# A change to a kernel

A Trainium2 kernel in raw Bass for eight cores. Each change is traced through the code before it is run; then its result is given, and at the end why.

## The inputs

From the reference program:

~~~python
kernel_name = 'mk_decoder_preln_d2_seqx_r2_6e9c13'
~~~

The reference program's inputs, by name, type and shape, before any split over the cores:

~~~text
x: float32 [8, 100, 512]
ctx_768: float32 [8, 722, 384]
L0_attn_time_decay: float32 [512]
L0_attn_time_first: float32 [512]
L0_attn_w_tk: float32 [512, 512]
L0_attn_w_tv: float32 [512, 512]
L0_attn_w_tr: float32 [512, 512]
L0_attn_w_ck: float32 [512, 2048]
L0_attn_w_cv: float32 [2048, 512]
L0_attn_w_cr: float32 [512, 512]
L0_attn_ln1_g: float32 [512]
L0_attn_ln1_b: float32 [512]
L0_attn_ln2_g: float32 [512]
L0_attn_ln2_b: float32 [512]
L0_attn_mix_k: float32 [1, 1, 512]
L0_attn_mix_v: float32 [1, 1, 512]
L0_attn_mix_r: float32 [1, 1, 512]
L0_attn_cmix_k: float32 [1, 1, 512]
L0_attn_cmix_r: float32 [1, 1, 512]
L0_xattn_Wq: float32 [512, 512]
L0_xattn_bq: float32 [512]
L0_xattn_Wk: float32 [384, 512]
L0_xattn_bk: float32 [512]
L0_xattn_Wv: float32 [384, 512]
L0_xattn_bv: float32 [512]
L0_xattn_Wo: float32 [512, 512]
L0_xattn_bo: float32 [512]
L0_ffn_centroids: float32 [8, 512]
L0_ffn_W1: float32 [8, 512, 2048]
L0_ffn_b1: float32 [8, 2048]
L0_ffn_W2: float32 [8, 2048, 512]
L0_ffn_b2: float32 [8, 512]
L1_attn_weight_q: float32 [512, 512]
L1_attn_weight_k: float32 [512, 512]
L1_attn_weight_v: float32 [512, 512]
L1_attn_theta: float32 [512]
L1_xattn_Wq: float32 [512, 1024]
L1_xattn_Wk: float32 [384, 1024]
L1_xattn_Wv: float32 [384, 1024]
L1_xattn_Wo: float32 [1024, 512]
L1_xattn_bo: float32 [512]
L1_ffn_qweights: int32 [6, 512, 512]
L1_ffn_scales: float32 [6, 512, 32]
L1_ffn_biases: float32 [6, 512]
L1_ffn_lora_a: float32 [6, 32, 512]
L1_ffn_lora_b: float32 [6, 512, 32]
L1_ffn_ln_gamma: float32 [3, 512]
L1_ffn_ln_beta: float32 [3, 512]
~~~

## The kernel

This version passes the check below. Parts that the changes do not touch are left out, as marked.

~~~python
from contextlib import ExitStack
import concourse.bass as bass
from concourse import mybir
from concourse.alu_op_type import AluOpType as ALU
F32, F32R, I32 = mybir.dt.float32, mybir.dt.float32r, mybir.dt.int32
ACT = mybir.ActivationFunctionType
AX = mybir.AxisListType
CORES = 8
P = 128
B, S, C = 8, 100, 512
KC = C // P
NKV, CKV = 722, 384
# ... lines 13 to 20 left out
NJ = FF // C
# ... lines 22 to 35 left out
def mlp_order(experts):
    n, lag = experts * NJ, 2 if experts == 1 else 3
    order = [(0, s) for s in range(lag)]
    for s in range(n):
        if s + lag < n:
            order.append((0, s + lag))
        order.append((1, s))
    return order
def stream():
    blocks = [("w", n) for n in ("w_tk", "w_tv", "w_tr")] + [("kv", "Wk"), ("kv", "Wv")]
# ... lines 46 to 49 left out
    blocks += [("kv", "xWk0"), ("w", "rq"), ("w", "rk"), ("w", "rv")]
    blocks += [("kv", "xWk1"), ("kv", "xWv0"), ("kv", "xWv1")]
# ... lines 52 to 56 left out
AT = {b: i for i, b in enumerate(STREAM)}
def places():
    at = [b % RING for b in range(len(STREAM))]
    after = [b - RING for b in range(len(STREAM))]
    mlp = [AT["w", ("L0", second, s)] for second, s in mlp_order(1)]
    cr, wq, wo = (AT["w", n] for n in ("w_cr", "Wq", "Wo"))
    owners = [AT["w", "w_tk"], AT["w", "w_tv"], AT["w", "w_tr"], AT["kv", "Wk"], mlp[0], mlp[1], cr, mlp[2], mlp[3], mlp[4],
              mlp[5], mlp[6], AT["kv", "Wv"], mlp[7], wq, wo]
    for b, owner in enumerate(owners, RING):
        after[b] = owner
# ... lines 67 to 80 left out
        self.eng, self.sem, self.n = eng, sem, 0
# ... lines 82 to 86 left out
class Core:
    def __init__(self, nc, ctx, d):
        self.nc, self.d, self.ctx = nc, d, ctx
        self.sems = {}
        self.ps = ctx.enter_context(nc.psum_tensor("ps", [P, 8, 512], F32))
# ... lines 92 to 103 left out
        self.xt = sb("xt", [P, KC, S])
# ... lines 105 to 128 left out
    def sem(self, name):
        if name not in self.sems:
            self.sems[name] = self.ctx.enter_context(self.nc.semaphore(name))
        return self.sems[name]
# ... lines 133 to 138 left out
    def load_block(self, sp, b):
# ... lines 140 to 142 left out
        sem, d = self.load[PLACE[b]], self.d
        if kind == "w":
            sp.dma_start(self.slot(b), d["w"][d["w_at"][what]].rearrange("p (k n) -> p k n", n=C)).then_inc(sem, 16)
        elif kind == "kv":
            sp.dma_start(self.slot(b)[:, 0:KX], d["kv"][d["kv_at"][what]].rearrange("p (k n) -> p k n", n=C)).then_inc(sem, 16)
# ... lines 148 to 168 left out
def keep_warm(m, pe, bank, n):
    for _ in range(n):
        pe.matmul(m.ps[:, bank, 0:P], m.ident[:, :], m.ident[:, :], start=True, stop=True)
def to_channels(m, pe, src, bank, chunks=KC):
    for k in range(chunks):
        last = pe.transpose(m.ps[:, bank, k * S:(k + 1) * S], src[:, k * P:(k + 1) * P], m.ident[0:S, 0:S])
    return last
def turned(m, bank, chunks=KC):
    return m.ps[:, bank, 0:chunks * S].rearrange("p (k s) -> p k s", s=S)
def linear_channels(m, pe, b, src, bank):
    m.wait_block(pe, b)
    for c in range(KC):
        for k in range(KC):
            last = pe.matmul(m.ps[:, bank, c * S:(c + 1) * S], m.slot(b)[:, k, c * P:(c + 1) * P], src[:, k, :],
                             start=k == 0, stop=k == KC - 1)
    return last
def linear_tokens(m, pe, b, src, bank, start=True, stop=True):
    m.wait_block(pe, b)
    for k in range(KC):
        last = pe.matmul(m.ps[0:S, bank, :], src[:, k, :], m.slot(b)[:, k, :], start=start and k == 0, stop=stop and k == KC - 1)
# ... lines 189 to 196 left out
class TimeMix:
# ... lines 198 to 205 left out
    def tensor(self, pe, beside):
        m = self.m
        pe.wait_ge(m.sem("const_load"), 16)
        keep_warm(m, pe, 7, 8)
        pe.wait_ge(m.sem("tm_norm"), 1)
        to_channels(m, pe, m.xn, 3).then_inc(m.sem("tm_turn"), 1)
        keep_warm(m, pe, 7, 12)
        for i, b in enumerate(self.blocks):
            if i == 2:
                beside()
            pe.wait_ge(m.sem("tm_mixed"), KC * (i + 1))
            linear_channels(m, pe, b, self.a[:, i], i).then_inc(m.sem("tm_mm"), 1)
# ... lines 218 to 223 left out
    def scalar(self, act, beside):
        m = self.m
        beside(0)
        act.wait_ge(m.sem("tm_k"), 1)
        for c in range(KC):
            act.activation(self.a[:, 0, c], self.k[:, c], ACT.Identity, bias=m.col("time_first", c)
                           ).then_inc(m.sem("tm_first"), 1)
        act.wait_ge(m.sem("wkv_diff"), 1)
        act.activation(self.t[:, :, :, :], self.t[:, :, :, :], ACT.Exp).then_inc(m.sem("wkv_exp"), 1)
        act.wait_ge(m.sem("tm_mm"), 2)
        act.activation(self.v[:, :, :], turned(m, 1), ACT.Copy).then_inc(m.sem("tm_v"), 1)
        beside(1)
        act.wait_ge(m.sem("wkv_diff"), 2)
        act.activation(self.qq[:, :, :], self.qq[:, :, :], ACT.Ln).then_inc(m.sem("wkv_exp"), 1)
        beside(2)
        act.wait_ge(m.sem("wkv_diff"), 3)
        act.activation(self.t[:, :, :, :], self.t[:, :, :, :], ACT.Exp).then_inc(m.sem("wkv_exp"), 1)
        act.wait_ge(m.sem("tm_mm"), 3)
        act.activation(self.r[:, :, :], turned(m, 2), ACT.Exp, scale=-1.0).then_inc(m.sem("tm_v"), 1)
        beside(3)
        act.wait_ge(m.sem("wkv_diff"), 4)
        act.activation(self.f[:, :, :, :], self.f[:, :, :, :], ACT.Exp).then_inc(m.sem("wkv_exp"), 1)
        beside(4)
    def vector(self, dve, own):
# ... lines 248 to 265 left out
        dve.tensor_copy(k_[:, :, :], turned(m, 0)).then_inc(m.sem("tm_k"), 1)
# ... lines 267 to 320 left out
class WideMLP:
    A_BANK, T_BANK, Y_BANK = 0, 2, 4
    def __init__(self, m, name, experts, pairs, bufs, relu, plain=None):
# ... lines 324 to 327 left out
        self.lag = 2 if relu else 3
# ... lines 329 to 334 left out
    def sem(self, n):
        return self.m.sem(f"{self.name}_{n}")
# ... lines 337 to 346 left out
    def high(self, act, i, part=slice(0, KC)):
# ... lines 348 to 352 left out
        ins = act.activation(self.pair(i)[:, 0, part], m.slot(self.raw[i])[:, part], ACT.Copy)
# ... lines 354 to 360 left out
    def product(self, pe, bank, src, i, start, stop):
        if i < self.whole:
            return linear_tokens(self.m, pe, self.raw[i], self.plain, bank, start, stop)
# ... lines 364 to 367 left out
        if i == 0:
            return self.first_product(pe, bank, src, w)
        for k in range(KC):
            for a, b in ((0, 0), (1, 0), (0, 1)):
                last = pe.matmul(self.m.ps[0:S, bank, :], src[:, a, k, :], w[:, b, k, :], start=start and k == 0 and a == b,
                                 stop=stop and k == KC - 1 and b == 1)
        return last
    def first_product(self, pe, bank, src, w):
        pe.wait_ge(self.sem("x_high"), 1)
        for a, b in ((0, 0), (0, 1), (1, 0)):
# ... lines 378 to 381 left out
            for k in range(KC):
                last = pe.matmul(self.m.ps[0:S, bank, :], src[:, a, k, :], w[:, b, k, :], start=k == 0 and a == b,
                                 stop=k == KC - 1 and a == 1)
        return last
    def tensor(self, pe, beside):
        m, n = self.m, self.n
        for s in range(-2, n + self.lag - 2):
            if s + 2 < n:
                t = s + 2
                if t >= 2:
                    pe.wait_ge(self.sem("evac"), t - 1)
                self.product(pe, self.A_BANK + t % 2, m.xp, self.index[0, t], True, True).then_inc(self.sem("a_mm"), 1)
            if 0 <= s + 1 < n:
                t = s + 1
                pe.wait_ge(self.sem("evac"), t + 1)
                if t >= 2:
                    pe.wait_ge(self.sem("hb"), t - 1)
                to_channels(m, pe, self.hs[:, t % 2], self.T_BANK + t % 2).then_inc(self.sem("turn"), 1)
            beside(s)
            b = s - self.lag + 2
            if b >= 0:
                e, j = divmod(b, NJ)
                pe.wait_ge(self.sem("h_low"), b + 1)
                if j == 0 and e >= 2:
                    pe.wait_ge(self.sem("y"), e - 1)
                self.product(pe, self.Y_BANK + e % 2, self.hp[:, b % 2], self.index[1, b], j == 0, j == NJ - 1
                             ).then_inc(self.sem("b_mm"), 1)
    def evac(self, act, t):
# ... lines 410 to 413 left out
        act.activation(self.hs[:, t % 2], m.ps[0:S, self.A_BANK + t % 2, :], ACT.Relu if self.relu else ACT.Copy
                       ).then_inc(self.sem("evac"), 1)
    def activate(self, act, t):
# ... lines 417 to 419 left out
        if self.relu:
            act.wait_ge(self.sem("turn"), t + 1)
            act.activation(self.hb[:, t % 2], turned(m, self.T_BANK + t % 2), ACT.Square).then_inc(self.sem("hb"), 1)
# ... lines 423 to 427 left out
    def round(self, act, t):
# ... lines 429 to 431 left out
        if t in self.fast:
            ins = act.activation(self.hp[:, t % 2, 0], self.hidden(t), ACT.Copy)
# ... lines 434 to 442 left out
    def scalar(self, act):
        n = self.n
        blocks = len(self.order)
        done = PAIRS
        for s in range(-2, n):
            if s >= -1 and s not in (0, 1) and done < blocks:
                self.high(act, done)
                done += 1
            if s >= 0 and s not in self.fast:
                self.round(act, s)
            if s + 2 < n:
                self.evac(act, s + 2)
            if s >= -1 and done < blocks:
                self.high(act, done)
                done += 1
            if 0 <= s + 1 < n:
                self.activate(act, s + 1)
    def vector(self, dve, finish, beside):
# ... lines 461 to 463 left out
        def bias(t):
# ... lines 465 to 467 left out
            dve.tensor_tensor(self.hb[:, t % 2], turned(m, self.T_BANK + t % 2), spread(m.col("b1", t * KC, KC)),
# ... lines 469 to 495 left out
def split_tokens_scalar(m, act, src, ready, name):
    act.wait_ge(*ready)
    act.activation(m.xp[:, 0], src, ACT.Copy).then_inc(m.sem(f"{name}_x_high"), 1)
# ... lines 499 to 502 left out
    def scalar(self, act, gate):
        self.high(act, 2)
        self.high(act, 3)
        self.evac(act, 0)
        self.high(act, 4)
        self.evac(act, 1)
        self.activate(act, 0)
        gate()
        self.evac(act, 2)
        self.high(act, 5)
        self.activate(act, 1)
        self.high(act, 6)
        self.evac(act, 3)
        self.activate(act, 2)
        self.high(act, 7)
        self.activate(act, 3)
# ... lines 519 to 540 left out
    def tensor(self, pe, ahead):
        m = self.m
        pe.wait_ge(m.sem("cm_norm"), 1)
        to_channels(m, pe, m.xn, 3).then_inc(m.sem("cm_turn"), 1)
        ahead(pe)
        def gate(s):
            if s != -1:
                return
            pe.wait_ge(m.sem("cm_mixed"), 2 * KC)
            linear_tokens(m, pe, self.cr, self.a[:, 2], self.GATE_BANK).then_inc(m.sem("cm_cr"), 1)
        pe.wait_ge(m.sem("cm_mixed"), KC)
        self.mlp.tensor(pe, gate)
    def scalar(self, act, ahead):
        m = self.m
        split_tokens_scalar(m, act, self.a[:, 1], (m.sem("cm_mixed"), KC), "L0")
        ahead()
        def gate():
            act.wait_ge(m.sem("cm_cr"), 1)
            act.wait_ge(m.sem("L0_x_low"), 1)
            act.activation(self.gate, m.ps[0:S, self.GATE_BANK, :], ACT.Exp, scale=-1.0).then_inc(m.sem("cm_exp"), 1)
        self.mlp.scalar(act, gate)
# ... lines 562 to 564 left out
        own(dve.tensor_tensor(m.x[:, :], m.x[:, :], m.u[:, :], ALU.add))
        dve.wait_ge(m.sem("cm_turn"), 1)
        for k in range(KC):
            own(dve.tensor_scalar(self.h[:, k, 1:], m.ps[:, 3, k * S:(k + 1) * S], m.col("ln2_g", k), m.col("ln2_b", k),
                                  ALU.mult, ALU.add))
        mix_tokens(m, dve, own, self.h, self.b[:, 0], [(self.a[:, 1 + i], n) for i, n in enumerate(("cmix_k", "cmix_r"))],
                   "cm_mixed")
        split_tokens_vector(m, dve, self.a[:, 1], "L0")
        def gate():
            dve.wait_ge(m.sem("cm_exp"), 1)
            own(dve.tensor_scalar(self.gate, self.gate, 1.0, None, ALU.add))
            own.settle()
            own(dve.reciprocal(self.gate, self.gate))
            own.settle()
        def finish(e):
            dve.wait_ge(m.sem("L0_b_mm"), NJ)
            own(dve.tensor_tensor(self.t[:, :], m.ps[0:S, WideMLP.Y_BANK, :], self.gate, ALU.mult))
            own.settle()
            own(dve.tensor_tensor(m.x[:, :], m.x[:, :], self.t[:, :], ALU.add))
            own.settle()
        self.mlp.vector(dve, finish, gate)
class KeysValues:
    def __init__(self, m, name, D, wk, wv, kt, vv, bias, banks, high=None):
        self.banks, self.highs = banks, high
        self.m, self.name, self.D, self.kt, self.vv, self.bias = m, name, D, kt, vv, bias
        self.w = wk + wv
        KG = 2 * KC
        self.groups = [("k", i, i, g) for i in range(len(wk)) for g in range(KG)]
        self.keys = len(self.groups)
        self.groups += [("v", i, len(wk) + i, r) for i in range(len(wv)) for r in range(KVC)]
        self.done = [max(g + 1 for g, group in enumerate(self.groups) if group[2] == b) for b in range(len(self.w))]
# ... lines 596 to 602 stand in the diff
        m = self.m
        m.wait_block(act, self.w[b])
        if b >= 2:
            act.wait_ge(m.sem(f"{self.name}_kv_mm"), self.done[b - 2])
        act.activation(self.highs[:, b % 2], m.slot(self.w[b])[:, 0:KX], ACT.Copy).then_inc(m.sem(f"{self.name}_w_high"), 1)
    def low(self, dve, b):
        m = self.m
        dve.wait_ge(m.sem(f"{self.name}_w_high"), b + 1)
        dve.tensor_tensor(m.ring_low[:, PLACE[self.w[b]], 0:KX], m.slot(self.w[b])[:, 0:KX], self.highs[:, b % 2].bitcast(F32),
                          ALU.subtract).then_inc(m.sem(f"{self.name}_w_low"), 1)
    def tensor(self, pe, lo, hi, chunks=(0, KX)):
        m = self.m
        if self.highs:
            pe.wait_ge(m.sem("ctx_low"), 2 * KX)
        else:
            pe.wait_ge(m.sem("ctx_load0"), 16)
# ... lines 619 to 627 stand in the diff
                passes = ((0, 0), (1, 0), (0, 1))
            else:
                m.wait_block(pe, self.w[b])
                if g >= KC:
                    pe.wait_ge(m.sem("ctx_load1"), 16)
                w, ctx = (m.slot(self.w[b]),), (m.ctx_t,)
                passes = ((0, 0),)
            for k in range(*chunks):
                for pw, pc in passes:
                    first, final = k == 0 and (pw, pc) == passes[0], k == KX - 1 and (pw, pc) == passes[-1]
                    if what == "k":
                        n, c = divmod(j, KC)
                        part = KPARTS[n]
                        last = pe.matmul(m.ps[:, bank, 0:part.stop - part.start], w[pw][:, k, c * P:(c + 1) * P], ctx[pc][:, k, part],
                                         start=first, stop=final)
                    else:
                        last = pe.matmul(m.ps[0:self.rows(j), bank, :], ctx[pc][:, k, j * P:j * P + self.rows(j)], w[pw][:, k, :],
                                         start=first, stop=final)
            if chunks[1] == KX:
                last.then_inc(m.sem(f"{self.name}_kv_mm"), 1)
    def scalar(self, act, lo, hi):
        m = self.m
# ... lines 650 to 656 stand in the diff
                to, of = self.kt[:, i * KC + c, part], m.ps[:, bank, 0:part.stop - part.start]
                if self.bias:
                    ins = act.activation(to, of, ACT.Identity, bias=m.col("bk", c))
                else:
                    ins = act.activation(to, of, ACT.Copy)
            else:
                if g == self.keys:
                    act.wait_ge(m.sem(f"{self.name}_pad"), 1)
                hs, n = C // self.D, self.rows(j)
                ins = act.activation(self.vv[0:n, j, i * hs:(i + 1) * hs, :],
                                     m.ps[0:n, bank, :].rearrange("p (h d) -> p h d", d=self.D), ACT.Copy)
            ins.then_inc(m.sem(f"{self.name}_kv"), 1)
    def vector_pad(self, dve):
        dve.memset(self.vv[:, KVC - 1], 0.0).then_inc(self.m.sem(f"{self.name}_pad"), 1)
class Attention:
    S_BANK, T_BANK, O_BANK, OUT_BANK = 0, 4, 7, 3
    N = H // 2
    TURNS = (slice(0, 5), slice(5, 10), slice(10, 2 * KVC))
    def __init__(self, m, name, D, kv, clip, bufs):
        self.m, self.name, self.D, self.kv, self.clip = m, name, D, kv, clip
        self.pr, self.pt, self.ot, self.qh = bufs
        self.slots = self.pr.shape[1]
        self.width = KPARTS[0].stop if clip else KH
        self.chunks = H * D // P
        self.early = 12 if clip else 14
    def sem(self, n):
        return self.m.sem(f"{self.name}_{n}")
    def head(self, p, j):
        return 4 * (p // 2) + p % 2 + 2 * j if self.clip else 2 * p + j
    def scores(self, j):
        b = self.S_BANK + 2 * j
# ... lines 688 to 699 left out
    def copied(self, p, b):
        if self.clip:
            return self.sem("pt_act"), 3 * p + b + 1
        return (self.sem("pt_dve"), p + 1) if b == 1 else (self.sem("pt_act"), 2 * p + b // 2 + 1)
    def ready(self):
        return self.sem("clip" if self.clip else "exp")
    def value_bank(self, p):
        last = p >= self.N - 2 if self.clip else p == self.N - 1
        return self.S_BANK if last else self.O_BANK
# ... lines 709 to 712 left out
    def tensor(self, pe, fill, project):
        m, D = self.m, self.D
        pe.wait_ge(m.sem("probs_pad"), 1)
        def score(p):
            c = p // 2 if self.clip else p
            pe.wait_ge(self.sem("q"), p + 1 if self.clip else p // KC + 1)
            if p >= 1:
                pe.wait_ge(self.sem("scores"), 2 * p)
            for n, part in enumerate((slice(0, self.width), slice(self.width, NKV))):
                for j in range(2):
                    rows = slice(j * P // 2, (j + 1) * P // 2)
                    last = pe.matmul(self.scores(j)[:, n, 0:part.stop - part.start], self.qh[rows, p, :], self.kv.kt[rows, c, part],
# ... lines 725 to 739 left out
        def out(p):
            for b in range(len(self.TURNS)):
                pe.wait_ge(*self.copied(p, b))
            if p == KC and not self.clip:
                pe.wait_ge(self.sem("half"), 1)
            at, c = (p % 2 * D, p // 2) if self.clip else (0, p % KC)
            for k in range(KVC):
                for j in range(2):
                    r = at + j * P // 2
                    last = pe.matmul(m.ps[r:r + D, self.value_bank(p), c * S:(c + 1) * S], self.kv.vv[:, k, self.head(p, j), :],
                                     self.pt[:, j * KVC + k, :], start=k == 0, stop=k == KVC - 1)
            last.then_inc(self.sem("o_mm"), 1)
        def values():
            pe.wait_ge(self.sem("kv"), len(self.kv.groups))
            pe.wait_ge(self.sem("pad"), 1)
        def spread_sums(n, lo, hi):
            pe.wait_ge(self.sem("rec"), n)
            if n == 1:
                pe.wait_ge(self.sem("scores"), H)
            else:
                pe.wait_ge(self.sem("spread"), -(-(self.chunks - 1) // KC))
            heads = P // D
            for c in range(lo, hi):
                for j in range(heads):
                    h = c * heads + j
                    last = pe.matmul(self.spread_at(c)[j * D:(j + 1) * D], m.rec[:, h:h + 1].to_broadcast([S, D]), m.ident[0:S, 0:S],
                                     start=True, stop=True)
            last.then_inc(self.sem("spread_mm"), 1)
        pe.wait_ge(self.sem("kv"), self.kv.keys)
        lag, N, most = (2 if self.clip else 1), self.N, self.chunks - 1
        if self.clip:
            fill(0)
        for i in range(N + lag - 1):
            if 1 <= i <= lag:
# ... lines 774 to 785 stand in the diff
        project(0, most - 1)
        spread_sums(2, most, most + 1)
        out(N - 1)
        project(most - 1, most + 1)
    def turned_bank(self, eng, p, b):
        part = self.TURNS[b]
        eng.wait_ge(self.sem("turn"), len(self.TURNS) * p + b + 1)
        return (self.pt[:, part, :].rearrange("p k s -> p (k s)"), self.m.ps[:, self.T_BANK + b, 0:(part.stop - part.start) * S])
    def scalar(self, act, extra=None):
        m = self.m
        def evac(p, b):
            to, of = self.turned_bank(act, p, b)
            act.activation(to, of, ACT.Copy).then_inc(self.sem("pt_act"), 1)
        def bounds(p):
            act.wait_ge(self.sem("scores"), 2 * p + 2)
            part = slice(self.slot(p, 0), self.slot(p, 0) + 2)
            act.activation(m.bound[:, part, 0], m.nmax[:, part, 0], ACT.Exp, bias=m.low_clamp[:, :]).then_inc(self.sem("bound"), 1)
        def exp(p, j):
            row = self.probs(p, j)
            if self.clip:
                act.activation(row, row, ACT.Exp, bias=self.nmax(p, j), scale=-1.0).then_inc(self.sem("exp"), 1)
            else:
                act.wait_ge(self.sem("scores"), 2 * p + j + 1)
                act.activation(row, row, ACT.Exp, bias=self.nmax(p, j), scale=-1.0, accum_out=self.sums(p, j)
                               ).then_inc(self.sem("exp"), 1)
        def spread_copy(n, lo, hi):
            act.wait_ge(self.sem("spread_mm"), n)
            act.activation(self.qh[:, lo:hi], self.spread_of(lo, hi), ACT.Copy).then_inc(self.sem("spread"), 1)
        lag, most = 2 if self.clip else 1, self.chunks - 1
        for i in range(self.N + lag):
            if i == self.N + lag - 1:
                for lo in range(0, most, KC):
                    spread_copy(1, lo, min(lo + KC, most))
            if self.clip:
                if i >= lag:
                    for b in range(3):
                        evac(i - lag, b)
# ... lines 823 to 826 left out
            else:
                if i < self.N:
                    exp(i, 0)
                if i >= lag:
                    evac(i - lag, 0)
                if i < self.N:
                    exp(i, 1)
                if i >= lag:
                    evac(i - lag, 2)
# ... lines 836 to 838 left out
    def vector(self, dve, own, extra=None):
        m = self.m
        def fetch(p, j):
# ... lines 842 to 844 left out
            least, op = (-CLAMP, ALU.max) if self.clip else (1.0, ALU.mult)
# ... lines 846 to 848 left out
        def clip(p, j):
            dve.wait_ge(self.sem("exp"), 2 * p + j + 1)
            row = self.probs(p, j)
            dve.tensor_scalar(row, row, m.bound[:, self.slot(p, j)], None, ALU.max, ALU.add, accum_out=self.sums(p, j)
                              ).then_inc(self.sem("clip"), 1)
# ... lines 854 to 859 left out
        def scale(n, pairs, lo, hi):
# ... lines 861 to 863 left out
            if hi <= KC and not self.clip:
                dve.wait_ge(self.sem("half"), 1)
                of = to
            else:
                of = turned(m, self.value_bank(pairs - 1))[:, lo % KC:lo % KC + hi - lo]
            ins = dve.tensor_tensor(to, of, self.qh[:, lo:hi], ALU.mult)
            if self.clip:
# ... lines 871 to 875 left out
        for i in range(N):
# ... lines 877 to 880 left out
            if self.clip:
                if i >= 1:
                    clip(i - 1, 0)
                    clip(i - 1, 1)
            else:
                if i == KC + 1:
                    dve.wait_ge(self.sem("o_mm"), KC)
                    dve.tensor_copy(self.ot[:, 0:KC], turned(m, self.O_BANK)).then_inc(self.sem("half"), 1)
# ... lines 889 to 892 left out
        if self.clip:
            clip(N - 1, 0)
            clip(N - 1, 1)
# ... lines 896 to 905 left out
class CrossAttention:
    def __init__(self, m, name, D, wq, wo, kv, biases, bufs):
        self.m, self.name, self.D, self.wq, self.wo, self.biases = m, name, D, wq, wo, biases
        self.core = Attention(m, name, D, kv, biases, bufs)
# ... lines 910 to 917 left out
    def sem(self, n):
        return self.m.sem(f"{self.name}_{n}")
    def tensor(self, pe, fill, beside_turn):
        m = self.m
        pe.wait_ge(self.sem("norm"), 1)
        to_channels(m, pe, m.xn, 3).then_inc(self.sem("x_turn"), 1)
        beside_turn()
        pe.wait_ge(self.sem("xt"), 1)
        for i, b in enumerate(self.wq):
            pe.wait_ge(self.sem("kv"), self.core.kv.last_use(self.q_banks[i]))
            linear_channels(m, pe, b, m.xt, self.q_banks[i]).then_inc(self.sem("q_mm"), 1)
        def project(lo, hi):
            for c in range(lo, hi):
                i, k = divmod(c, KC)
                b = self.wo[i]
                m.wait_block(pe, b)
                pe.wait_ge(self.sem("ot"), self.turns(c))
                last = pe.matmul(m.ps[0:S, Attention.OUT_BANK, :], self.ot[:, c, :], m.slot(b)[:, k, :], start=c == 0,
                                 stop=c == self.parts * KC - 1)
                if k == KC - 1:
                    last.then_inc(self.sem("out_mm"), 1)
        self.core.tensor(pe, fill, project)
    def scalar(self, act, fill, extra):
        m = self.m
        act.wait_ge(self.sem("x_turn"), 1)
        act.activation(m.xt[:, :, :], turned(m, 3), ACT.Copy).then_inc(self.sem("xt"), 1)
        fill()
        self.core.scalar(act, extra)
    def vector(self, dve, own, extra=None, beside_query=None, beside_out=None):
# ... lines 947 to 956 left out
        for i in range(self.parts):
            dve.wait_ge(self.sem("q_mm"), i + 1)
            q = turned(m, self.q_banks[i])
# ... lines 960 to 973 left out
class Experts:
# ... lines 975 to 980 left out
        self.before = sb("before", [S, E, E])
# ... lines 982 to 989 left out
        sp.dma_start(self.before[:, :, :], m.d["before"]).then_inc(m.sem("gate_load"), 16)
    def tensor(self, pe):
        m = self.m
        pe.wait_ge(m.sem("moe_norm"), 1)
        to_channels(m, pe, m.xn, 3).then_inc(m.sem("moe_x_turn"), 1)
        keep_warm(m, pe, 7, 5)
        def gate_scores(pe):
            pe.wait_ge(m.sem("moe_xt"), 1)
            pe.wait_ge(m.sem("gate_load"), 48)
            for k in range(KC):
                last = pe.matmul(m.ps[0:S, 7, 0:E], m.xt[:, k, :], self.cen[:, k, :], start=k == 0, stop=k == KC - 1)
            last.then_inc(m.sem("gate_mm"), 1)
        self.mlp.beside_first = gate_scores
        def biases(s):
            if s == 2:
                pe.wait_ge(m.sem("gates"), 1)
                pe.transpose(m.ps[0:E, 7, 0:S], self.rank[:, :], m.ident[0:S, 0:S]).then_inc(m.sem("gate_mm"), 1)
            elif s == self.mlp.n:
                pe.wait_ge(m.sem("gate_t"), 1)
                pe.matmul(m.ps[0:S, self.B2_BANK, :], self.gt[:, :], self.b2, start=True, stop=True).then_inc(m.sem("gate_mm"), 1)
        self.mlp.tensor(pe, biases)
    def scalar(self, act):
        m = self.m
        split_tokens_scalar(m, act, turned(m, 3), (m.sem("moe_x_turn"), 1), "moe")
        act.activation(m.xt[:, :, :], turned(m, 3), ACT.Copy).then_inc(m.sem("moe_xt"), 1)
        act.wait_ge(m.sem("gate_mm"), 1)
        act.activation(self.sc[:, :], m.ps[0:S, 7, 0:E], ACT.Exp, scale=-1.0).then_inc(m.sem("gate_exp"), 1)
        act.wait_ge(m.sem("a_exp"), H)
        act.activation(m.nmax[:, 0], m.low_clamp[:, :], ACT.Gelu)
        self.mlp.scalar(act)
# ... lines 1020 to 1027 left out
    def vector(self, dve, own, at_end):
# ... lines 1029 to 1031 left out
        split_tokens_vector(m, dve, m.xt[:, :, :], "moe")
# ... lines 1033 to 1070 left out
class Retention:
    def __init__(self, m, sb, q, k):
        self.m, self.q, self.k = m, q, k
        self.theta = sb("theta", [P, KC])
        self.decay = sb("decay", [S, S])
        self.st = sb("ret_s", [S, S])
        self.blocks = [AT["w", n] for n in ("rq", "rk", "rv")]
        for i, b in enumerate(self.blocks):
            m.free[b] = (m.sem("ret_mm"), i + 1)
    def sync(self, sp):
        sp.dma_start(self.decay[:, :], self.m.d["decay"]).then_inc(self.m.sem("decay_load"), 16)
    def tensor(self, pe, between):
        m = self.m
        between(pe, 0)
        pe.wait_ge(m.sem("ret_norm"), 1)
        to_channels(m, pe, m.xn, 3).then_inc(m.sem("ret_turn"), 1)
        between(pe, 1)
        pe.wait_ge(m.sem("ret_xt"), 1)
        for i, b in enumerate(self.blocks[0:2]):
            linear_channels(m, pe, b, m.xt, i).then_inc(m.sem("ret_mm"), 1)
        linear_tokens(m, pe, self.blocks[2], m.xt, 2).then_inc(m.sem("ret_mm"), 1)
        between(pe, 2)
        pe.wait_ge(m.sem("ret_qk"), 2)
        for k in range(KC):
            last = pe.matmul(m.ps[0:S, 3, 0:S], self.k[:, k, :], self.q[:, k, :], start=k == 0, stop=k == KC - 1)
        last.then_inc(m.sem("ret_s_mm"), 1)
        between(pe, 3)
        pe.wait_ge(m.sem("ret_s"), 1)
        pe.wait_ge(m.sem("ret_v"), 1)
        pe.matmul(m.ps[0:S, 0, :], self.st[:, :], m.o[:, 0:C], start=True, stop=True).then_inc(m.sem("ret_o_mm"), 1)
        between(pe, 4)
    def scalar(self, act, between):
# ... lines 1103 to 1116 stand in the diff
            dve.wait_ge(m.sem("ret_mm"), i + 1)
            dve.tensor_tensor(to[:, :, :], turned(m, i), spread(self.theta[:, :]), ALU.mult).then_inc(m.sem("ret_qk"), 1)
        dve.wait_ge(m.sem("decay_load"), 16)
        dve.wait_ge(m.sem("ret_s_mm"), 1)
        dve.tensor_tensor(self.st[:, :], m.ps[0:S, 3, 0:S], self.decay[:, :], ALU.mult).then_inc(m.sem("ret_s"), 1)
        dve.wait_ge(m.sem("ret_o_mm"), 1)
        own(dve.tensor_tensor(m.x[:, :], m.ps[0:S, 0, :], m.x[:, :], ALU.add))
        own.settle()
class Quantised:
    HALF = 7.5
    Y_BANK, T_BANK, D_BANK = 0, 3, 4
    OWN = 3
    LOW = 32
    ROWS = LOW + LAYERS
    def __init__(self, m, sb, la, la_t, lb, bias, bias_full):
        self.m, self.la, self.la_t, self.lb = m, la, la_t, lb
        self.bias, self.bias_full = bias[0:self.ROWS, 0], bias_full
        self.both = sb("own_rows_of_bias", [self.ROWS, LAYERS])
        self.own_layer = sb("own_layer", [self.ROWS, LAYERS, S], F32R)
        self.q = [AT["q", i] for i in range(LAYERS)]
        self.s = [AT["scale", i] for i in range(LAYERS)]
        for i in range(LAYERS):
            m.free[self.q[i]] = (m.sem("f_mm"), i + 1)
            m.free[self.s[i]] = self.weighted(i)
    def sync(self, sp):
        m = self.m
        sp.wait_ge(m.sem("a_out_mm"), 1)
        sp.wait_ge(m.sem("moe_b_mm"), E * NJ)
        sp.dma_start(self.la[:, :, :, :], m.d["lora_a"]).then_inc(m.sem("lora_load"), 16)
        for j in range(KC):
# ... lines 1147 to 1159 left out
    def bias_high(self, act, keys_values):
# ... lines 1161 to 1163 left out
        act.activation(self.bias, self.bias_full[:, :], ACT.Copy).then_inc(m.sem("f_bias"), 1)
# ... lines 1165 to 1215 left out
    def bank(self, i):
        return self.m.ps[0:S, self.Y_BANK + i % 3, :]
    def tensor(self, pe):
        m = self.m
        def biases(i):
            pe.matmul(self.bank(i), self.own_layer[:, i, :], self.bias, start=True, stop=False)
        self.delta(pe, 0)
        pe.wait_ge(m.sem("f_own"), 2)
        pe.wait_ge(m.sem("f_bias"), 2)
        biases(0)
        keep_warm(m, pe, self.Y_BANK + 1, 7)
        for i in range(LAYERS):
            even = i % 2 == 0
            if even:
                pe.wait_ge(m.sem("f_h"), i // 2 + 1)
                to_channels(m, pe, m.xn if i == 0 else m.u, self.T_BANK).then_inc(m.sem("f_turn"), 1)
                pe.wait_ge(m.sem("f_xt"), i // 2 + 1)
            else:
                pe.wait_ge(m.sem("f_norm"), i // 2 + 1)
                to_channels(m, pe, m.xn, self.T_BANK).then_inc(m.sem("f_turn"), 1)
            for k in range(KC):
                if not even:
                    pe.wait_ge(m.sem("f_gelu"), KC * (i // 2) + k + 1)
                pe.wait_ge(m.sem("f_sum"), KC * i + k + 1)
                last = pe.matmul(self.bank(i), m.xt[:, k, :], m.slot(self.q[i])[:, k, :], start=False, stop=k == KC - 1)
            last.then_inc(m.sem("f_mm"), 1)
            if i + 1 < LAYERS:
                self.delta(pe, i + 1)
            if even:
                for b in range(i + 1, min(i + 3, LAYERS)):
                    biases(b)
                keep_warm(m, pe, self.T_BANK, 4)
    def scalar(self, act):
        m = self.m
        for i in range(LAYERS):
            act.wait_ge(m.sem("f_turn"), i + 1)
            if i % 2 == 0:
                act.activation(m.xt[:, :, :], turned(m, self.T_BANK), ACT.Copy).then_inc(m.sem("f_xt"), 1)
            else:
                for k in range(KC):
                    g = (i // 2) * KC + k
                    act.activation(m.xt[:, k, :], m.ps[:, self.T_BANK, k * S:(k + 1) * S], ACT.Gelu, scale=m.col("gamma", g),
                                   bias=m.col("beta", g)).then_inc(m.sem("f_gelu"), 1)
    def vector(self, dve, own):
# ... lines 1260 to 1265 left out
        for i in range(LAYERS):
            bank = self.bank(i)
            dve.wait_ge(m.sem("f_mm"), i + 1)
            if i % 2 == 0:
                norm(m, dve, own, bank, m.xn[:, :], EPS * self.HALF ** 2).then_inc(m.sem("f_norm"), 1)
# ... lines 1271 to 1276 left out
            elif i < LAYERS - 1:
                dve.scalar_tensor_tensor(m.u[:, :], bank, 1 / self.HALF, m.u[:, :], ALU.mult, ALU.add).then_inc(m.sem("f_h"), 1)
                self.add(dve, i + 1)
                dve.wait_ge(m.sem("f_h"), i // 2 + 2)
            else:
                dve.scalar_tensor_tensor(m.x[:, :], bank, 1 / self.HALF, m.x[:, :], ALU.mult, ALU.add).then_inc(m.sem("f_out"), 1)
def build(nc, d):
    with ExitStack() as ctx:
# ... lines 1285 to 1306 left out
        kv0 = KeysValues(m, "a", 32, [AT["kv", "Wk"]], [AT["kv", "Wv"]], kt0, vv0, True, (6, 5, 7))
# ... lines 1308 to 1311 left out
        kv1 = KeysValues(m, "b", 64, [AT["kv", f"xWk{i}"] for i in range(2)], [AT["kv", f"xWv{i}"] for i in range(2)], kt1, vv1, False, (6, 7, 4, 5), kv_high)
        x1 = CrossAttention(m, "b", 64, [AT["w", f"xWq{i}"] for i in range(2)], [AT["w", f"xWo{i}"] for i in range(2)], kv1, False,
                            (pr1, pt1, ot1, qh1))
        ffn = Quantised(m, sb, la, la_t, lb, bias, moe.rows)
        N0, N1 = len(kv0.groups), len(kv1.groups)
        CUTS = (0, 3, 4, 6, 8, N1 - 4)
        def heads_load(sp, i):
            sp.dma_start(m.bo_row[:, :], d["bo"][i:i + 1].to_broadcast([S, C])).then_inc(m.sem(f"bo_load{i}"), 16)
        with nc.Block() as block:
            @block.sync
            def _(sp):
# ... lines 1323 to 1328 left out
                m.load_block(sp, AT["kv", "Wk"])
                m.load_block(sp, AT["w", "w_tr"])
                sp.dma_start(m.ctx_t[:, :, KPARTS[1]], d["ctx"][:, :, KPARTS[1]]).then_inc(m.sem("ctx_load1"), 16)
                for b in range(AT["kv", "Wv"], RING):
                    m.load_block(sp, b)
                after = AT["kv", "xWv1"]
# ... lines 1335 to 1340 left out
                    if b == after:
                        sp.wait_ge(m.sem("a_out_mm"), 1)
                        heads_load(sp, 1)
                        ffn.sync(sp)
                    if b == AT["scale", 1]:
                        ffn.sync_bias(sp)
                sp.wait_ge(m.sem("f_out"), 1)
                sp.dma_start(d["out"], m.x[:, :]).then_inc(m.sem("store"), 16)
                sp.wait_ge(m.sem("store"), 16)
            @block.tensor
            def _(pe):
                tm.tensor(pe, lambda: kv0.tensor(pe, 0, 2))
                kv0.tensor(pe, 2, 6)
                kv0.tensor(pe, 6, 7, (0, 2))
                tm.tensor_back(pe)
                kv0.tensor(pe, 6, 7, (2, KX))
                kv0.tensor(pe, 7, 8)
                cmix.tensor(pe, lambda pe: kv0.tensor(pe, 8, 10))
                kv0.tensor(pe, 10, N0 - 2)
                def values(i):
                    if i < 3:
                        kv0.tensor(pe, N0 - 2, N0 - 1, (i, i + 1))
                    else:
                        kv0.tensor(pe, N0 - 1, N0)
                x0.tensor(pe, lambda i: values(i + 1), lambda: values(0))
                keep_warm(m, pe, 7, 12)
                moe.tensor(pe)
                pe.wait_ge(m.sem("moe_y"), E - 1)
                ret.tensor(pe, lambda pe, i: kv1.tensor(pe, CUTS[i], CUTS[i + 1]))
                def beside_turn():
# ... lines 1371 to 1377 stand in the diff
                def beside_scans(i):
                    if i == 2:
                        kv0.scalar(act, 0, 2)
                    if i == 4:
                        kv0.scalar(act, 2, 8)
                def beside_heads(i):
                    if i < 2:
                        kv0.scalar(act, N0 - 2 + i, N0 - 1 + i)
                tm.scalar(act, beside_scans)
                cmix.scalar(act, lambda: kv0.scalar(act, 8, 10))
                kv0.scalar(act, 10, N0 - 2)
                x0.scalar(act, lambda: moe.scalar_ahead(act), beside_heads)
                moe.scalar(act)
                act.wait_ge(m.sem("moe_turn"), E * NJ)
                act.wait_ge(m.sem("moe_hg"), E * NJ)
                kv1.high(act, 0)
                act.wait_ge(m.sem("moe_h_low"), E * NJ)
                act.wait_ge(m.sem("moe_b_mm"), E * NJ - 1)
                kv1.high(act, 1)
                ret.scalar(act, lambda i: kv1.scalar(act, CUTS[i], CUTS[i + 1]))
                kv1.scalar(act, CUTS[2], kv1.done[0])
                kv1.high(act, 2)
                kv1.scalar(act, kv1.done[0], kv1.done[1])
                kv1.high(act, 3)
                kv1.scalar(act, kv1.done[1], N1 - 4)
                x1.scalar(act, lambda: kv1.scalar(act, N1 - 4, N1 - 2), lambda i: kv1.scalar(act, N1 - 2, N1) if i == 0 else None)
                ffn.bias_high(act, (m.sem("b_kv_mm"), N1))
                ffn.scalar(act)
            @block.gpsimd
            def _(pool):
                own = Steps(pool, m.sem("pool_own"))
                pool.memset(m.power[:, :], -0.5).then_inc(m.sem("power"), 1)
                pool.wait_ge(m.sem("power"), 1)
                inverse_deviation(m, pool, 1)
                inverse_deviation(m, pool, 2)
                inverse_deviation(m, pool, 3)
                pool.wait_ge(m.sem("tm_back"), 1)
                pool.memset(pr0[:, :, NKV:], 0.0).then_inc(m.sem("probs_pad"), 1)
                inverse_deviation(m, pool, 4)
                moe.gpsimd_ahead(pool)
                inverse_deviation(m, pool, 5)
                def split_context(t):
                    step, odd = divmod(t - 4, 2)
                    k, quarter = divmod(step, 4)
                    if odd or not 0 <= k < KX:
                        return
                    part = KPARTS[quarter % 2]
                    if quarter < 2:
                        pool.wait_ge(m.sem("a_out_mm"), 1)
                        own(pool.tensor_copy(m.ctx_high[:, k, part], m.ctx_t[:, k, part]))
                    else:
                        own.settle()
                        pool.tensor_tensor(m.ctx_low[:, k, part], m.ctx_t[:, k, part], m.ctx_high[:, k, part].bitcast(F32),
                                           ALU.subtract).then_inc(m.sem("ctx_low"), 1)
                moe.gpsimd(pool, own, split_context)
                inverse_deviation(m, pool, 6)
                inverse_deviation(m, pool, 7)
                for i in range(ffn.OWN):
                    ffn.weight_pool(pool, own, i)
# ... lines 1437 to 1443 left out
            def _(dve):
# ... lines 1445 to 1450 left out
                moe.vector(dve, own, lambda: kv1.low(dve, 0))
                ret.vector(dve, own, lambda: (kv1.low(dve, 1), ffn.own_parts(dve, own)))
                kv1.vector_pad(dve)
                kv1.low(dve, 2)
                kv1.low(dve, 3)
                x1.vector(dve, own, None, lambda: ffn.factors(dve), lambda: ffn.bias_low(dve))
# ... lines 1457 to 1462 left out
def kernel(**inputs):
# ... lines 1464 to 1491 left out
    for kind in ("w", "kv"):
# ... lines 1493 to 1523 left out
~~~

## The check

Each version is built for the chip and then run in the instruction-level simulator with its race detector on. The run must end, and the outputs must be finite and agree with the reference within bounds. A version can fail by a data race, a semaphore race, a deadlock, NaN or inf, wrong values, a read of memory that it has not written, or a refusal by the build. The simulator fills memory that was never written with NaN and refuses most reads of bytes that still belong to an earlier tile.

## Change 1, to the kernel above

~~~diff
--- before.py
+++ after.py
@@ -596,7 +596,11 @@
         for b, block in enumerate(self.w):
             m.free[block] = (m.sem(f"{name}_kv_mm"), self.done[b])
     def last_use(self, bank):
-        return max([g + 1 for g in range(len(self.groups)) if self.banks[g % len(self.banks)] == bank], default=1)
+        return max([g + 1 for g in range(len(self.groups)) if self.bank(g) == bank], default=1)
+    def bank(self, g):
+        if self.highs and g == len(self.groups) - 1:
+            return Attention.O_BANK
+        return self.banks[g % len(self.banks)]
     def rows(self, r):
         return P if r < KVC - 1 else KVR
     def high(self, act, b):
@@ -619,9 +623,9 @@
         for g in range(lo, hi):
             what, i, b, j = self.groups[g]
             n = len(self.banks)
+            bank = self.bank(g)
             if g >= n and chunks[0] == 0:
-                pe.wait_ge(m.sem(f"{self.name}_kv"), g - n + 1)
-            bank = self.banks[g % n]
+                pe.wait_ge(m.sem(f"{self.name}_kv"), max(e + 1 for e in range(g) if self.bank(e) == bank))
             if self.highs:
                 pe.wait_ge(m.sem(f"{self.name}_w_low"), b + 1)
                 w, ctx = (self.highs[:, b % 2], m.ring_low[:, PLACE[self.w[b]]]), (m.ctx_high, m.ctx_low)
@@ -650,7 +654,7 @@
         for g in range(lo, hi):
             what, i, _, j = self.groups[g]
             act.wait_ge(m.sem(f"{self.name}_kv_mm"), g + 1)
-            bank = self.banks[g % len(self.banks)]
+            bank = self.bank(g)
             if what == "k":
                 n, c = divmod(j, KC)
                 part = KPARTS[n]
@@ -774,12 +778,15 @@
                 fill(i)
             if i < N:
                 score(i)
-            if i == lag:
+            if i == lag and self.clip:
                 values()
             if i >= lag + 1:
                 out(i - lag - 1)
             if i >= lag:
                 turn(i - lag)
+            if i == lag and not self.clip:
+                fill(i + 1)
+                values()
         spread_sums(1, 0, most)
         out(N - 2)
         turn(N - 1)
@@ -1103,14 +1110,14 @@
         m = self.m
         act.activation(self.theta[:, :], m.col("theta", 0, KC), ACT.Exp, scale=0.0).then_inc(m.sem("ret_theta"), 1)
         between(0)
-        act.wait_ge(m.sem("ret_turn"), 1)
-        act.activation(m.xt[:, :, :], turned(m, 3), ACT.Copy).then_inc(m.sem("ret_xt"), 1)
         between(1)
         act.wait_ge(m.sem("ret_mm"), 3)
         act.activation(m.o[:, 0:C], m.ps[0:S, 2, :], ACT.Copy).then_inc(m.sem("ret_v"), 1)
     def vector(self, dve, own, after_norm):
         m = self.m
         norm(m, dve, own, m.x[:, :], m.xn[:, :]).then_inc(m.sem("ret_norm"), 1)
+        dve.wait_ge(m.sem("ret_turn"), 1)
+        dve.tensor_copy(m.xt[:, :, :], turned(m, 3)).then_inc(m.sem("ret_xt"), 1)
         after_norm()
         dve.wait_ge(m.sem("ret_theta"), 1)
         for i, to in enumerate((self.q, self.k)):
@@ -1371,7 +1378,7 @@
                     ffn.turn_factors(pe)
                     kv1.tensor(pe, N1 - 4, N1 - 2)
                     pe.wait_ge(m.sem("f_factor"), 2)
-                x1.tensor(pe, lambda i: kv1.tensor(pe, N1 - 2, N1), beside_turn)
+                x1.tensor(pe, lambda i: kv1.tensor(pe, N1 - 3 + i, N1 - 2 + i), beside_turn)
                 ffn.tensor(pe)
             @block.scalar
             def _(act):
~~~

### Trace

1. The diff, hunk by hunk.
 - `last_use` and the new `bank(g)`: the last group of the KeysValues that has `highs` (kv1) moves to `Attention.O_BANK`, which is 7.
 - `KeysValues.tensor`: the wait before reusing a bank becomes "the latest earlier group in the same bank", on `{name}_kv`.
 - `KeysValues.scalar`: takes its bank from `bank(g)`.
 - `Attention.tensor`: without clip, `values()` moves behind `turn(0)`, and a new `fill(2)` stands in front of it.
 - `Retention`: the copy of PSUM bank 3 into `m.xt`, with `ret_xt`, moves from the scalar to the vector engine.
 - `build`: x1's fill becomes one group per call, `kv1.tensor(pe, N1 - 3 + i, N1 - 2 + i)`.

2. Sizes. NKV = 722 gives six row groups, matching `TURNS` ending at `2*KVC` = 12. KC = 4, so KG = 8. kv1 has 16 key groups and 12 value groups, so N1 = 28; kv0 has 8 + 6 = 14. kv1's banks are (6,7,4,5): group 24 is in 6, 25 in 7, 26 in 4, and 27 was in 5 and is now in 7. kv0 is built without `high`, so `self.highs` is None and its banks stay the same.

3. The new wait in `KeysValues.tensor`. For g = 4 of kv1, the latest earlier group in bank 6 is 0, so the wait is for 1, as before (g - n + 1 = 1). For g = 15, bank 5 was last used by 11: wait 12, as before. For g = 27, bank 7 was last used by 25: wait 26, where the old wait was 24. For kv0, g = 6 with its partial chunks waits only when `chunks[0] == 0`, unchanged, and has value 4 = 6 - 3 + 1. The max is never over an empty list, because g >= n guarantees an earlier user. The wait closes against earlier kv1 users of bank 7.

4. Retention on the vector engine. Does DVE wait for something behind itself? `ret_turn` needs PE to finish `between(pe, 0)` (groups 0 to 2, needing `w_low` 1, supplied by `kv1.low(dve, 0)` inside `moe.vector`) and `ret_norm`, which DVE issued just before. None of these groups waits on `kv`. So DVE proceeds. `kv1.low(dve, 1)` follows and needs `w_high` 2, which ACT raises before `ret.scalar`. No cycle.

5. Is the new `tensor_copy` legal and ordered? It has one PSUM input and an SBUF output; the Trainium skill's VectorE and PSUM pages allow reads of PSUM by that engine. Bank 3 is next written by the `ret_s_mm` matmuls, behind `ret_qk` 2, which DVE raises later than the copy in its queue, after matmuls that themselves consumed `ret_xt`. The old bytes of `m.xt` were read by PE in `gate_scores`, ahead of the transposes that raise `ret_turn`. Later, ACT overwrites `m.xt` in x1 behind `b_x_turn`, after PE has consumed it. ACT's `between(1)` needs only `kv_mm` 4, and PE reaches group 3 right after the turn. This hunk closes.

6. The new order in x1's `Attention.tensor`, with lag = 1. Trip i = 0: `score(0)`. Trip i = 1: `fill(1)` runs group 26 into bank 4; `score(1)`; `turn(0)`; `fill(2)` runs group 27 into bank 7; `values()` waits `b_kv` 28 and `b_pad`. Trip i = 2: `score(2)`, `out(0)`, `turn(1)`. Both fills cover 26 and 27 exactly once, so `kv_mm` still reaches 28.

7. Does ACT deadlock? ACT evacuates 24 and 25 through `fill()`, then enters `core.scalar`, where `extra` at i == 0 performs `kv1.scalar(act, N1 - 2, N1)`. The call site of `extra` is not printed; the printed `exp(0,0)` and `exp(0,1)` come first in trip 0 and the left-out lines 836 to 838 follow. Group 27 on PE needs `turn(0)`, which rests on the exps of pair 0. If `extra` follows both exps, ACT then waits `kv_mm` 28 and PE can supply it. That order has no cycle.

8. Does `last_use` change a query wait? `linear_channels` in x1 waits `self.core.kv.last_use(self.q_banks[i])`. For bank 7 the value rises from 26 to 28; for bank 5 it falls from 28 to 24. Before the query products only groups up to 25 are issued, so a q bank of 7 would wait for ever. `q_banks` is set in left-out lines 910 to 917, so this stays open and cannot carry the verdict.

9. `turn(0)` and the T banks. `turned_bank` reads `self.m.ps[:, self.T_BANK + b, ...]`, so the turns of pair 0 write banks 4, 5 and 6. Who still holds them? Bank 6: the last group is 24, evacuated in `fill()`. Bank 5: last group is now 23, evacuated by `kv1.scalar(act, kv1.done[1], N1 - 4)`. Bank 4: group 26, issued by PE just before, in `fill(1)`, and read by ACT only in `extra(0)`.

10. What orders ACT's read of group 26 before the transposes of `turn(0)` into bank 4? Formerly `values()` did, with `pe.wait_ge(self.sem("kv"), len(self.kv.groups))` in front of `turn(0)`. That wait now stands behind it. `score(1)` waits `scores` 2, raised by DVE's fetches of pair 0, which say nothing about ACT. The wait of `fill(2)` is only for 26 and stands behind the turn as well. The exps of pair 0, which the turn needs as data, precede the evacuation of group 26 in ACT's trip 0 as placed in step 7. So the exps' semaphores do not cover that evacuation.

11. By hand: ACT finishes `exp(0,0)` and goes on to `exp(0,1)`; group 26 sits in bank 4 with `b_kv` = 26. PE is past `score(1)`; `TURNS[0]` is chunks 0 to 4, all of head 0, and its transposes write bank 4. ACT then copies group 26 from that bank, while or after it is overwritten. The skill's PSUM page says that TensorE writing a bank and quadrant while ScalarE reads it is a collision that the hardware does not arbitrate. PE program order orders matmul 26 before the transposes but not ACT's read between them.

12. Could `turn` carry its own wait on `b_kv` 27? Its body lies in the left-out lines 725 to 739. No printed wait does it, and under the old order none was needed, since `values()` covered all 28 evacuations.

13. Group 27 in bank 7 against `out(0)`, which writes bank 7: `values()` waits 28 first, so it closes. `pt` and `vv` reads in `out` are likewise behind `values()`.

14. Weighing. The retention move and the renumbered waits hold. On the printed lines, the moved `values()` leaves bank 4 unprotected between ACT's evacuation of group 26 and PE's `turn(0)`, an unordered PSUM write after read. A query bank of 7 would stop the run earlier, but that rests on an unprinted line; an unprinted wait in `turn` would rescue bank 4. The forecast is a data race on PSUM bank 4.

Verdict before the run: it fails with a data race (chance of passing: 30 in 100).

### Result

The version failed with a data race.

~~~text
PsumBankConflict: PSUM bank conflict (core 0): Activation READ(ps) and the earlier PE WRITE(ps) both use PSUM bank 4, partitions 0-31, and nothing orders them: the earlier instruction is PE instruction #1752 and engine Activation is only synchronized with PE instructions through #1743.
Prior Instruction I-2510 :  PE Matmult out=[dt.float32@ps_set+2448:[[4096, 128], [1, 100]]] in=[dt.float32@ident_set:[[128, 100], [1, 100]], dt.float32@pr1_set+512:[[3072, 100], [1, 128]]] start_tensor_calc=True stop_tensor_calc=True is_transpose=True tile_size=(128, 128) tile_position=(0, 0)  update:S[b_turn]++1
Current Instruction I-3741 : ACT Activation wait:S[b_kv_mm]>=27 out=[dt.float32@vv1_set+4608:[[6144, 128], [1, 512]]] in=[dt.float32@ps_set+2048:[[4096, 128], [1, 512]], 0, 1, 0] func=ActivationFunctionType.Copy  update:S[b_kv]++1
~~~

## Trying a fix

Steps 10 and 11 found this. PE #1752 is the `TURNS[0]` transpose ending at `ps` offset 2448, in bank 4; the Activation behind `b_kv_mm` 27 reads group 26 at offset 2048. Before `turn(0)`, PE must wait for `b_kv` 27; 28 would deadlock with the later `fill(2)`.

~~~diff
--- before.py
+++ after.py
@@ -779,4 +779,6 @@
             if i < N:
                 score(i)
+            if i == lag and not self.clip:
+                pe.wait_ge(self.sem("kv"), len(self.kv.groups) - 1)
             if i == lag and self.clip:
                 values()
~~~

ACT raises `b_kv` to 27 when group 26 has left bank 4, so the transposes come after its read. ACT then waits for group 27, which PE issues after `turn(0)` with no further need of ACT beyond count 26, so no cycle appears. The remaining risk is a buffer shared between `pt1` and what the late group 27 reads, since the allocations are left out. Chance of passing: 76 in 100.

The patched version passed the check.

The patched version passed in the simulator; it was not run on a chip. The patch cures the fault at the moved wait and keeps every hunk. It gives up the overlap of `turn(0)` with ACT's emptying of group 26. One wording is off: the transpose starts at "offset 2448" and does not end there. The forecast's absence of a cycle rests on the left-out call of `extra`; the pass bears it out, and no sharing with `pt1` showed as a fault.

## Why change 1 failed

The rule is that TensorE may write a PSUM bank, in the quadrants that another engine still reads, only when that read is ordered before the write, here by a wait directly or through a chain of waits. Before the change, `values()` stood ahead of `turn(0)` and supplied that wait.

A chip is harmed too: the Trainium skill's PSUM page says that a TensorE write and a ScalarE read of one bank and quadrant at once are not arbitrated; a transpose landing first also replaces the group's values.

The trace in hindsight. The forecast was right, by the real cause, and steps 9 to 11 decided it. Step 7 rested on the unprinted call site of `extra`, and steps 8 and 12 on the unprinted `q_banks` and body of `turn`. The result settles step 12: no wait inside `turn` protected the bank. Step 8's stop over a query bank of 7 did not occur, as the run got past the query products. Step 7's order of ACT fits the message, and the patched version ran to its end with `extra` unchanged, so that order made no deadlock.

To carry over. When a wait is moved later past instructions that write PSUM, list every bank those instructions write and check that another engine's pending read or write in the same quadrants of each bank is still ordered before them, directly or through other waits; program order on TensorE does not cover ScalarE's read in between.
